# A change to a kernel

A Trainium2 kernel in Tile for eight cores. Each change is traced through the code before it is run; then its result is given, and at the end why.

## The inputs

From the reference program:

~~~python
kernel_name = 'mk_prb_d2_jaxref_r8_2454fa'
~~~

The reference program's inputs, by name, type and shape, before any split over the cores:

~~~text
L0_attn_x: bfloat16 [2, 1024, 128]
L0_attn_Wq: bfloat16 [128, 1024]
L0_attn_bq: bfloat16 [1024]
L0_attn_Wkv: bfloat16 [128, 256]
L0_attn_bkv: bfloat16 [256]
L0_attn_Wo: bfloat16 [1024, 128]
L0_ffn_router_w: bfloat16 [128, 14]
L0_ffn_w1: bfloat16 [14, 128, 256]
L0_ffn_b1: bfloat16 [14, 256]
L0_ffn_w2: bfloat16 [14, 256, 128]
L0_ffn_b2: bfloat16 [14, 128]
L1_attn_W_in: bfloat16 [128, 512]
L1_attn_W_delta: bfloat16 [256, 256]
L1_attn_b_delta: bfloat16 [256]
L1_attn_W_B: bfloat16 [256, 16]
L1_attn_W_C: bfloat16 [256, 16]
L1_attn_A_log: bfloat16 [256, 16]
L1_attn_D_param: bfloat16 [256]
L1_attn_W_out: bfloat16 [256, 128]
L1_ffn_gate_w: bfloat16 [8, 128]
L1_ffn_w1: bfloat16 [8, 512, 128]
L1_ffn_w2: bfloat16 [8, 128, 512]
~~~

## The kernel

This version passes the check below.

~~~python
import math
from contextlib import ExitStack
import numpy as np
import ml_dtypes
import concourse.bass as bass
from concourse import mybir
F32 = mybir.dt.float32
BF = mybir.dt.bfloat16
ALU = mybir.AluOpType
ACTF = mybir.ActivationFunctionType
AX = mybir.AxisListType
GROUPS = [list(range(8))]
ALL = ("core_a", "core_b", "hbm")
ORDERED = {mybir.EngineType.Activation, mybir.EngineType.DVE, mybir.EngineType.SP, mybir.EngineType.PE}
LNEXP = "natural_log_exp_and_others"
def input_shard_spec():
    return {
        "L0_attn_x": ("core_a", None, None),
        "L1_attn_W_delta": (None, ("core_b", "hbm")),
        "L1_attn_b_delta": (("core_b", "hbm"),),
        "L1_attn_A_log": (("core_b", "hbm"), None),
        "L1_attn_D_param": (("core_b", "hbm"),),
        "L1_ffn_w1": (ALL, None, None),
        "L1_ffn_w2": (ALL, None, None),
    }
def _tables():
    bf = ml_dtypes.bfloat16
    pos = np.arange(1024, dtype=np.float32)[:, None]
    inv = np.exp(-math.log(10000.0) * np.arange(0, 128, 2, dtype=np.float32) / 128)
    ang = pos * inv[None, :]
    pe = np.zeros((1024, 128), np.float32)
    pe[:, 0::2] = np.sin(ang)
    pe[:, 1::2] = np.cos(ang)
    peT = np.ascontiguousarray(pe.T)
    own = np.zeros((4, 128, 288), np.float32)
    for j in range(4):
        own[j, :, 0:256] = peT[:, j::4]
        own[j, :, 256:288] = np.arange(128)[:, None] <= 4 * np.arange(32)[None, :] + j
    mis = np.zeros((128, 248), np.float32)
    mis[:, 0:128] = np.eye(128)
    for d in range(8):
        mis[16 * d:16 * d + 16, 128 + 56 + d] = 1
    return dict(peT=peT.astype(bf), own=own.astype(bf), mis=mis.astype(bf))
def kernel(tc, ins, outs):
    nc = tc.nc
    T = {k: nc.inline_tensor(v, name="tab_" + k) for k, v in _tables().items()}
    V, S, G, PE = nc.vector, nc.scalar, nc.gpsimd, nc.tensor
    sy = nc.sync
    out = outs[0]
    cbd = [nc.dram_tensor(f"cbd{h}", [8 * 128], BF) for h in range(2)]
    ohd = nc.dram_tensor("ohd", [14 * 256], BF)
    with tc.tile_pool(name="w", bufs=1) as wp, tc.tile_pool(name="s", bufs=1) as sp, \
            tc.tile_pool(name="r", bufs=2) as rp, \
            tc.tile_pool(name="ps", bufs=5, space=bass.MemoryType.PSUM) as psp, \
            tc.tile_pool(name="pa", bufs=1, space=bass.MemoryType.PSUM) as pap:
        def ps(shape=(128, 512), dt=F32):
            return psp.tile(list(shape), dt, name="ps", tag="ps")
        main = ExitStack()
        main.enter_context(tc.block(name="main", schedule_with_timeline_sim=True))
        main.enter_context(tc.manual_schedule(engines=ORDERED))
        b_pe = PE.partition_id() // 4
        def table(name):
            tc.keep_in_program_order(S.preload_act_table_set(name))
        table(LNEXP)
        def load(name, shape, src, eng=None):
            t = wp.tile(list(shape), BF, name=name)
            (eng or sy).dma_start(out=t[:], in_=src)
            return t
        x = ins["L0_attn_x"]
        xk = wp.tile([128, 2, 4, 128], BF, name="xk")
        xkv = x[0, :, :].rearrange("(h p g) d -> h p g d", h=2, g=4)
        for h in range(2):
            sy.dma_start(out=xk[:, h, :, :], in_=xkv[h, :, :, :])
        mis = load("mis", (128, 248), T["mis"][:, :], S)
        rw = load("rw", (128, 14), ins["L0_ffn_router_w"][:, :], S)
        wkv = load("wkv", (128, 256), ins["L0_attn_Wkv"][:, :])
        wq = load("wq", (128, 1024), ins["L0_attn_Wq"][:, :])
        j_sy = sy.partition_id() % 4
        own = wp.tile([128, 288], BF, name="own")
        sy.dma_start(out=own[:], in_=T["own"][bass.ds(j_sy, 1), :, :])
        peT = load("peT", (128, 1024), T["peT"][:, :])
        w10 = load("w10", (128, 14, 256), ins["L0_ffn_w1"][:, :, :].rearrange("e d f -> d e f"))
        we1 = load("we1", (128, 4, 128), ins["L1_ffn_w1"][0, :, :].rearrange("(p c) d -> p c d", c=4))
        we2 = load("we2", (128, 512), ins["L1_ffn_w2"][0, :, :])
        bk = load("bk", (128, 1), ins["L0_attn_bkv"][0:128].rearrange("(d o) -> d o", o=1), G)
        bq = load("bq", (128, 8), ins["L0_attn_bq"][:].rearrange("(h d) -> d h", d=128), G)
        b1 = load("b1", (14, 256), ins["L0_ffn_b1"][:, :], G)
        b2 = load("b2", (14, 128), ins["L0_ffn_b2"][:, :], G)
        bv = load("bv", (128, 1), ins["L0_attn_bkv"][128:256].rearrange("(d o) -> d o", o=1), G)
        dpar = wp.tile([128, 1], BF, name="dpar")
        G.memset(dpar[:], 0.0)
        wout = wp.tile([128, 4, 128], BF, name="wout")
        wno = wp.tile([128, 2, 64], BF, name="wno")
        ident = mis[:, 0:128]
        mask = own[:, 256:288]
        eps = wp.tile([128, 1], F32, name="eps")
        V.memset(eps[:], 1e-5)
        nh = wp.tile([128, 1], F32, name="nh")
        V.memset(nh[:], -0.5)
        junk = wp.tile([128, 512], BF, name="junk")
        V.memset(junk[:], 0.0)
        warm = pap.tile([128, 512], F32, name="warm", tag="yp")
        for _ in range(8):
            PE.matmul(warm[:], lhsT=junk[:, 0:128], rhs=junk[:], start=True, stop=True)
        j_v = V.partition_id() % 4
        b_v = V.partition_id() // 4
        vv = sp.tile([128, 8, 132], BF, name="vv")
        V.memset(vv[:, :, 128:129], 1.0)
        identf = wp.tile([128, 128], F32, name="identf")
        G.tensor_copy(out=identf[:], in_=ident)
        rwf = sp.tile([128, 14], F32, name="rwf")
        G.tensor_copy(out=rwf[:], in_=rw[:])
        ohT = sp.tile([128, 256], BF, name="ohT")
        G.memset(ohT[:], 0.0)
        xo = sp.tile([128, 2, 128], BF, name="xo")
        bkf = sp.tile([128, 1], F32, name="bkf")
        G.tensor_copy(out=bkf[:], in_=bk[:])
        bvf = sp.tile([128, 1], F32, name="bvf")
        G.tensor_copy(out=bvf[:], in_=bv[:])
        bqf = sp.tile([128, 8], F32, name="bqf")
        G.tensor_copy(out=bqf[:], in_=bq[:])
        mvk = sp.tile([128, 2, 4, 2], F32, name="mvk")
        rsk = sp.tile([128, 2, 4], F32, name="rsk")
        kept = {}
        def once(name, shape, dt=F32):
            if name not in kept:
                kept[name] = sp.tile(shape, dt, name=name)
            return kept[name]
        def ln_stats(xs, mv, nm, gap=None):
            n = len(xs)
            st = once("st" + nm, [128, n, 6])
            for k in range(n):
                V.bn_stats(out=st[:, k, :], in_=xs[k])
            if gap:
                gap()
            for k in range(n):
                V.bn_aggr(out=mv[k], in_=st[:, k, :])
        def rstd_act(h):
            S.activation(out=rsk[:, h, :], in_=mvk[:, h, :, 1], func=ACTF.Ln, bias=eps[:, 0:1])
            S.activation(out=rsk[:, h, :], in_=rsk[:, h, :], func=ACTF.Exp, scale=-0.5)
        def ln_apply(o, xin, mean, rs, eng=V):
            eng.tensor_scalar(out=o, in0=xin, scalar1=mean, scalar2=rs, op0=ALU.subtract, op1=ALU.mult)
        xnk = sp.tile([128, 2, 4, 128], BF, name="xnk")
        xnT = sp.tile([128, 1024], BF, name="xnT")
        kT = sp.tile([128, 1024], BF, name="kT")
        xno = sp.tile([128, 2, 128], F32, name="xno")
        xnoTf = sp.tile([128, 2, 128], F32, name="xnoTf")
        xnoT = sp.tile([128, 256], BF, name="xnoT")
        def ln_norm(h, eng):
            for g in range(4):
                ln_apply(xnk[:, h, g, :], xk[:, h, g, :], mvk[:, h, g, 0:1], rsk[:, h, g:g + 1], eng)
        def ln_T(h):
            tp = ps((128, 4, 128), BF)
            for g in range(4):
                PE.transpose(tp[:, g, :], xnk[:, h, g, :], ident)
                if h == 0:
                    PE.matmul(warm[:, 0:128 if g < 3 else 512], lhsT=ident,
                              rhs=xnk[:, 0, 0 if g == 3 else g:g + 1, :].rearrange("p g d -> p (g d)"), start=True,
                              stop=True)
            o = xnT[:, h * 512:(h + 1) * 512].rearrange("d (p g) -> d g p", g=4)
            if h == 0:
                S.copy(out=o, in_=tp[:])
            else:
                V.tensor_copy(out=o, in_=tp[:])
        kps = {}
        def k_mm(h, eng):
            p = kps[h] = ps()
            sl = slice(h * 512, (h + 1) * 512)
            PE.matmul(p[:], lhsT=wkv[:, 0:128], rhs=xnT[:, sl], start=True, stop=eng is not S)
            if eng is S:
                PE.matmul(p[:], lhsT=ident, rhs=peT[:, sl], start=False, stop=True)
                S.activation(out=kT[:, sl], in_=p[:], func=ACTF.Identity, bias=bkf[:, 0:1])
        def k_out(h):
            sl = slice(h * 512, (h + 1) * 512)
            V.scalar_tensor_tensor(out=kT[:, sl], in0=kps[h][:], scalar=bkf[:, 0:1], in1=peT[:, sl], op0=ALU.add,
                                   op1=ALU.add)
        def v_mm(h):
            p = ps((128, 4, 128))
            for k in range(4):
                kb = 4 * h + k
                PE.matmul(p[:, k, :], lhsT=xnT[:, kb * 128:(kb + 1) * 128], rhs=wkv[:, 128:256], start=True, stop=True)
            S.copy(out=vv[:, 4 * h:4 * h + 4, 0:128], in_=p[:])
        qT = sp.tile([128, 8, 8, 32], BF, name="qT")
        def q_mm(hh, eng):
            p = ps((128, 2, 256))
            for k in range(2):
                h = hh * 2 + k
                PE.matmul(p[:, k, :], lhsT=wq[:, h * 128:(h + 1) * 128], rhs=xnoT[:], start=True, stop=eng is V)
                if eng is not V:
                    PE.matmul(p[:, k, :], lhsT=ident, rhs=own[:, 0:256], start=False, stop=True)
            for k in range(2):
                h = hh * 2 + k
                o = qT[:, h, :, :].rearrange("p g r -> p (g r)")
                if eng is V:
                    V.scalar_tensor_tensor(out=o, in0=p[:, k, :], scalar=bqf[:, h:h + 1], in1=own[:, 0:256],
                                           op0=ALU.add, op1=ALU.add)
                else:
                    S.activation(out=o, in_=p[:, k, :], func=ACTF.Identity, bias=bqf[:, h:h + 1])
        scale = 1.0 / math.sqrt(128)
        oT = sp.tile([128, 2, 8, 4, 32], BF, name="oT")
        zall = sp.tile([128, 4, 4], F32, name="zall")
        class Chunk:
            def __init__(self, c):
                self.c = c
                self.order = ([0, 1] if c > 1 else []) + [2 * c, 2 * c + 1] + list(range(2 if c > 1 else 0, 2 * c))
                self.left = {0: 0, 2: 0}
                for kb in self.order:
                    for blk in self.blocks(kb):
                        self.left[blk // 2 * 2] += 1
                self.seen = set()
                self.pend = []
                self.todo = list(self.order)
                self.oa = None
            def blocks(self, kb):
                return range(2 if kb == 2 * self.c + 1 else 0, 4)
            def score(self, n=1):
                c = self.c
                for _ in range(n):
                    kb = self.todo.pop(0)
                    off = 256 if kb == 2 * c + 1 else 0
                    p = ps()
                    PE.matmul(p[:, off:], lhsT=kT[:, kb * 128:(kb + 1) * 128],
                              rhs=qT[:, :, 2 * c + off // 256:2 * c + 2, :].rearrange("p h g r -> p g h r"),
                              start=True, stop=True)
                    pt = rp.tile([128, 512], BF, name="pt", tag="pt", bufs=8)
                    S.activation(out=pt[:, off:], in_=p[:, off:], func=ACTF.Exp, scale=scale)
                    if kb >= 2 * c:
                        v = pt[:, off:off + 256].rearrange("p (h r) -> p h r", h=8)
                        G.tensor_tensor(out=v, in0=v, in1=mask.unsqueeze(1).to_broadcast([128, 8, 32]), op=ALU.mult)
                    self.pend.append((kb, pt))
            def pv(self, n=1):
                if self.oa is None:
                    self.oa = pap.tile([128, 4, 256], F32, name="oa", tag="oa")
                for _ in range(n):
                    kb, pt = self.pend.pop(0)
                    for blk in self.blocks(kb):
                        bank = blk // 2 * 2
                        self.left[bank] -= 1
                        PE.matmul(self.oa[:, blk, 0:129], lhsT=pt[:, blk * 128:(blk + 1) * 128], rhs=vv[:, kb, 0:129],
                                  start=bank not in self.seen, stop=self.left[bank] == 0)
                        self.seen.add(bank)
            def norm(self):
                rz = rp.tile([128, 4, 1], F32, name="rz", tag="rz")
                V.reciprocal(out=rz[:], in_=self.oa[:, :, 128:129])
                self.on = rp.tile([128, 4, 128], BF, name="on", tag="on")
                V.tensor_tensor(out=self.on[:], in0=self.oa[:, :, 0:128], in1=rz[:].to_broadcast([128, 4, 128]),
                                op=ALU.mult)
                V.tensor_copy(out=zall[:, self.c, :], in_=self.oa[:, :, 128])
            def flip(self, eng=None):
                c = self.c
                p = ps((128, 4, 128), BF)
                for blk in range(4):
                    PE.transpose(p[:, blk, :], self.on[:, blk, :], ident)
                g0 = 2 * (c % 2)
                o = oT[:, c // 2, :, g0:g0 + 2, :].rearrange("p h g r -> p g h r")
                src = p[:].rearrange("p b (h r) -> p (b h) r", h=4).rearrange("p (g h) r -> p g h r", g=2)
                if eng is V:
                    for g in range(2):
                        V.tensor_scalar(out=o[:, g, :, :], in0=src[:, g, :, :], scalar1=bvf[:, 0:1], scalar2=None,
                                        op0=ALU.add)
                else:
                    S.activation(out=o, in_=src, func=ACTF.Identity, bias=bvf[:, 0:1])
        wr = sp.tile([128, 2], F32, name="wr")
        oh = sp.tile([128, 2, 14], F32, name="oh")
        ex = sp.tile([128, 2, 14], F32, name="ex")
        def route():
            lp = ps((128, 2, 14))
            for h in range(2):
                PE.matmul(lp[:, h, :], lhsT=xnoTf[:, h, :], rhs=rwf[:], start=h == 0, stop=h == 1)
            mx = sp.tile([128, 2, 1], F32, name="mx")
            V.reduce_max(out=mx[:], in_=lp[:], axis=AX.X)
            V.tensor_tensor(out=oh[:], in0=lp[:], in1=mx[:].to_broadcast([128, 2, 14]), op=ALU.is_ge)
            V.tensor_tensor(out=ex[:], in0=lp[:], in1=mx[:].to_broadcast([128, 2, 14]), op=ALU.subtract)
        def route_w():
            sm = sp.tile([128, 2], F32, name="sm")
            for h in range(2):
                S.activation(out=ex[:, h, :], in_=ex[:, h, :], func=ACTF.Exp, accum_out=sm[:, h:h + 1])
            return sm
        def route_T():
            op = ps((14, 2, 128))
            for h in range(2):
                PE.transpose(op[:, h, :], oh[:, h, :], identf[:])
            V.tensor_copy(out=ohT[0:14, :], in_=op[:].rearrange("p a b -> p (a b)"))
        msk = [sp.tile([128, 7, 256], BF, name=f"msk{k}") for k in range(2)]
        xm = [sp.tile([128, 7, 256], BF, name=f"xm{k}") for k in range(2)]
        def load_msk(k):
            sy.dma_start(out=msk[k][:].rearrange("p e t -> p (e t)"),
                         in_=ohd[1792 * k:1792 * k + 1792].rearrange("(o f) -> o f", o=1).to_broadcast([128, 1792]))
        hid = []
        def masks_pe(e, n):
            p = ps((128, 2, 256))
            for k in range(n):
                PE.matmul(p[:, k, :], lhsT=mis[:, e + k:e + k + 1].to_broadcast([128, 128]), rhs=ohT[:], start=True,
                          stop=True)
            V.tensor_tensor(out=xm[0][:, e:e + n, :], in0=p[:, 0:n, :],
                            in1=xnoT[:].unsqueeze(1).to_broadcast([128, n, 256]), op=ALU.mult)
        def masks(k, lo, n):
            V.tensor_tensor(out=xm[k][:, lo:lo + n, :], in0=msk[k][:, lo:lo + n, :],
                            in1=xnoT[:].unsqueeze(1).to_broadcast([128, n, 256]), op=ALU.mult)
        def ffn0_in(e):
            if not hid:
                hid.append(pap.tile([128, 2, 256], F32, name="hid", tag="yp"))
            for c in range(2):
                PE.matmul(hid[0][:, c, :], lhsT=w10[:, e, c::2], rhs=xm[e // 7][:, e % 7, :], start=(e + c == 0),
                          stop=(e + c == 14))
        def ffn0_bias():
            for c in range(2):
                PE.matmul(hid[0][:, c, :], lhsT=b1[:, c::2], rhs=ohT[0:14, :], start=False, stop=False)
        gm = [[sp.tile([128, 14, 128], BF, name=f"gm{c}{h}") for h in range(2)] for c in range(2)]
        gt = sp.tile([128, 2, 256], BF, name="gt")
        def ffn0_act():
            S.activation(out=gt[:], in_=hid[0][:], func=ACTF.Gelu)
        def ffn0_mask(c, h, ks=(0, 1)):
            sl = slice(h * 128, (h + 1) * 128)
            for k in ks:
                V.tensor_tensor(out=gm[c][h][:, 7 * k:7 * k + 7, :], in0=msk[k][:, :, sl],
                                in1=gt[:, c, sl].unsqueeze(1).to_broadcast([128, 7, 128]), op=ALU.mult)
        x1 = sp.tile([128, 2, 128], F32, name="x1")
        xn1Tf = sp.tile([128, 2, 128], F32, name="xn1Tf")
        xw = [128, 129]
        xn1T = [sp.tile([128, xw[h]], BF, name=f"xn1T{h}") for h in range(2)]
        xall = [sp.tile([128, 8, xw[h]], BF, name=f"xall{h}") for h in range(2)]
        xas = {}
        sms = {}
        def x1_moe(h, c, es=range(14)):
            if c + es[0] == 0:
                xas[h] = pap.tile([128, 128], F32, name="xmoe", tag="yp")
            p = xas[h]
            for e in es:
                PE.matmul(p[:], lhsT=gm[c][h][:, e, :], rhs=w20[:, e, c, :], start=(e == 0 and c == 0), stop=False)
            if c + es[-1] == 14:
                PE.matmul(p[:], lhsT=ohT[0:14, h * 128:(h + 1) * 128], rhs=b2[:], start=False, stop=True)
        def x1_wo(h):
            pw = pap.tile([128, 128], F32, name="xwo", tag="oa") if h else ps((128, 128))
            for k in range(8):
                PE.matmul(pw[:], lhsT=oT[:, h, k, :, :].rearrange("p g r -> p (g r)"), rhs=wo[:, k, :],
                          start=(k == 0), stop=(k == 7))
            xa = rp.tile([128, 128], F32, name="xa", tag="xa")
            sms[h] = (xa, pw)
        def x1_sum(h, gap=None):
            xa, pw = sms[h]
            V.tensor_tensor(out=xa[:], in0=pw[:], in1=xo[:, h, :], op=ALU.add)
            if gap:
                gap()
            V.scalar_tensor_tensor(out=x1[:, h, :], in0=xas[h][:], scalar=wr[:, h:h + 1], in1=xa[:],
                                   op0=ALU.mult, op1=ALU.add)
        def x1_norm(h, between=None, gap=None):
            mv = once(f"mvx{h}", [128, 2])
            if gap:
                gap()
            ln_stats([x1[:, h, :]], [mv[:]], f"x{h}", gap)
            if gap:
                gap()
            rs = once(f"rsx{h}", [128, 1])
            V.tensor_scalar(out=rs[:], in0=mv[:, 1:2], scalar1=1e-5, scalar2=None, op0=ALU.add)
            G.tensor_tensor(out=rs[:], in0=rs[:], in1=nh[:], op=ALU.pow)
            if between:
                between()
            xn = rp.tile([128, 128], F32, name="xn1", tag="xn1")
            ln_apply(xn[:], x1[:, h, :], mv[:, 0:1], rs[:, 0:1])
            xas[h] = xn
        def x1_send(h):
            tp = ps((128, 128))
            PE.transpose(tp[:], xas[h][:], identf[:])
            if h == 0:
                V.tensor_copy(out=xn1T[h][:, 0:128], in_=tp[:])
            else:
                S.copy(out=xn1T[h][:, 0:128], in_=tp[:])
            with tc.collective(replica_groups=GROUPS, shared_outs=[xall[h][:]], sems=1) as cc:
                (recv,) = cc.sems
                cc.remote_dma_broadcast_einops(xall[h][:], xn1T[h][:], remote_sem=recv, repeat="R p f -> S p R f")
                cc.wait_inc(recv, 16, acquire=[xall[h][:]])
            S.copy(out=xn1Tf[:, h, :], in_=tp[:])
        zin = sp.tile([128, 16], F32, name="zin")
        ones = sp.tile([128, 1], BF, name="ones")
        G.memset(ones[:], 1.0)
        flag = sp.tile([1, 1], mybir.dt.int32, name="flag")
        def guard_count():
            z = zall[:].rearrange("p a b -> p (a b)")
            G.tensor_scalar(out=zin[:], in0=z, scalar1=1e-30, scalar2=None, op0=ALU.is_gt)
            V.scalar_tensor_tensor(out=zin[:], in0=z, scalar=1e30, in1=zin[:], op0=ALU.is_lt, op1=ALU.mult,
                                   accum_out=xn1T[1][:, 128:129])
        def guard_sum():
            p = ps((1, 8))
            PE.matmul(p[:], lhsT=ones[:], rhs=xall[1][:, :, 128], start=True, stop=True)
            bad = sp.tile([1, 8], F32, name="bad")
            tot = sp.tile([1, 1], F32, name="tot")
            S.activation(out=bad[:], in_=p[:], func=ACTF.Copy, scale=-1.0, bias=2048.0, accum_out=tot[:])
            S.copy(out=flag[:], in_=tot[:])
        def attention_by_max():
            mrow = rp.tile([128, 128], F32, name="xa", tag="xa")
            mbig = rp.tile([128, 128], F32, name="xn1", tag="xn1")
            mk = rp.tile([128, 4, 32], BF, name="mk", tag="mk")
            V.tensor_copy(out=mk[:], in_=mask.unsqueeze(1).to_broadcast([128, 4, 32]))
            mp = ps((128, 128), BF)
            PE.transpose(mp[:], mk[:].rearrange("p h r -> p (h r)"), ident)
            V.tensor_copy(out=mrow[:], in_=mp[:])
            V.tensor_scalar(out=mbig[:], in0=mrow[:], scalar1=1.0, scalar2=3e38, op0=ALU.subtract, op1=ALU.mult)
            for blk in range(8):
                nk = (blk + 1) * 128
                parts = [(lo, min(512, nk - lo)) for lo in range(0, nk, 512)]
                for hq in range(2):
                    qb = rp.tile([128, 4, 32], BF, name="mk", tag="mk")
                    V.tensor_copy(out=qb[:], in_=qT[:, 4 * hq:4 * hq + 4, blk, :])
                    m2 = rp.tile([128, 2], F32, name="m2", tag="m2")
                    sc = []
                    for k, (lo, n) in enumerate(parts):
                        p = ps()
                        PE.matmul(p[:, 0:n], lhsT=qb[:].rearrange("p h r -> p (h r)"), rhs=kT[:, lo:lo + n], start=True,
                                  stop=True)
                        t = rp.tile([128, 512], F32, name="th", tag="a", bufs=5)
                        V.tensor_copy(out=t[:, 0:n], in_=p[:, 0:n])
                        if lo + n == nk:
                            V.tensor_tensor(out=t[:, n - 128:n], in0=t[:, n - 128:n], in1=mrow[:], op=ALU.mult)
                            V.tensor_tensor(out=t[:, n - 128:n], in0=t[:, n - 128:n], in1=mbig[:], op=ALU.add)
                        V.reduce_max(out=m2[:, k:k + 1], in_=t[:, 0:n], axis=AX.X)
                        sc.append(t)
                    m = m2[:, 0:1]
                    if len(parts) == 2:
                        V.tensor_tensor(out=m, in0=m, in1=m2[:, 1:2], op=ALU.max)
                    o = ps((128, 132))
                    for k, (lo, n) in enumerate(parts):
                        V.tensor_scalar(out=sc[k][:, 0:n], in0=sc[k][:, 0:n], scalar1=m, scalar2=None, op0=ALU.subtract)
                        e = rp.tile([128, 512], BF, name="pt", tag="pt", bufs=8)
                        S.activation(out=e[:, 0:n], in_=sc[k][:, 0:n], func=ACTF.Exp, scale=scale)
                        ep = ps((128, 4, 128), BF)
                        for i in range(n // 128):
                            PE.transpose(ep[:, i, :], e[:, i * 128:(i + 1) * 128], ident)
                        et = rp.tile([128, 512], BF, name="pt", tag="pt", bufs=8)
                        V.tensor_copy(out=et[:, 0:n], in_=ep[:, 0:n // 128, :].rearrange("p a b -> p (a b)"))
                        for i in range(n // 128):
                            PE.matmul(o[:, 0:129], lhsT=et[:, i * 128:(i + 1) * 128], rhs=vv[:, lo // 128 + i, 0:129],
                                      start=(lo + i == 0), stop=(lo + (i + 1) * 128 == nk))
                    rz = rp.tile([128, 1], F32, name="sm1", tag="sm1")
                    V.reciprocal(out=rz[:], in_=o[:, 128:129])
                    w = rp.tile([128, 128], BF, name="mk", tag="mk")
                    V.tensor_scalar(out=w[:], in0=o[:, 0:128], scalar1=rz[:, 0:1], scalar2=None, op0=ALU.mult)
                    wp_ = ps((128, 128), BF)
                    PE.transpose(wp_[:], w[:], ident)
                    S.activation(out=oT[:, blk // 4, 4 * hq:4 * hq + 4, blk % 4, :],
                                 in_=wp_[:].rearrange("p (h r) -> p h r", h=4), func=ACTF.Identity, bias=bvf[:, 0:1])
        def again():
            for d in (st, m1, hts, xas, sms, gst):
                d.clear()
            attention_by_max()
            for h in range(2):
                x1_moe(h, 0)
                x1_moe(h, 1)
                x1_wo(h)
                x1_sum(h)
                x1_norm(h)
                x1_send(h)
                gate_a(h)
                gate_b(h)
                gate_c(h)
                gate_d(h)
                moe_in(h)
                moe_rep(h)
                moe_xc(h)
                for e in range(8):
                    moe_l1(h, e)
                    moe_l2(h, e)
                moe_out(h)
            for h in range(2):
                pre_u(h)
                pre_uo(h)
                pre_delta(h)
                pre_bc(h)
                pre_du(h)
                pre_d(h)
                for i in range(8):
                    spread(h, i)
                    tile_a(h, i)
                    tile_b(h, i)
                    tile_scan(h, i)
                    if i:
                        tile_y(h, i - 1)
                tile_c(h, 7)
                tile_y(h, 7)
                mamba_out(h)
                final_mm(h)
                final_add(h)
        wall = sp.tile([128, 8, 1024], BF, name="wall")
        def expert_T():
            wtp = ps((128, 8, 128), BF)
            for c in range(4):
                PE.transpose(wtp[:, c, :], we1[:, c, :], ident)
            for c in range(4):
                PE.transpose(wtp[:, 4 + c, :], we2[:, c::4], ident)
            return wtp
        def send_experts(wtp):
            wt = sp.tile([128, 1024], BF, name="wt")
            wtpf = wtp[:].rearrange("p a b -> p (a b)")
            V.tensor_copy(out=wt[:], in_=wtpf)
            with tc.collective(replica_groups=GROUPS, shared_outs=[wall[:]], sems=1, stream="w") as cc:
                (recv,) = cc.sems
                cc.remote_dma_broadcast_einops(wall[:], wt[:], remote_sem=recv, repeat="R p f -> S p R f")
                cc.wait_inc(recv, 16, acquire=[wall[:]])
        nA = sp.tile([128, 8], F32, name="nA")
        winh = sp.tile([128, 256], BF, name="winh")
        wnoh = sp.tile([128, 2, 64], BF, name="wnoh")
        wbr = sp.tile([128, 2, 8, 16], BF, name="wbr")
        wcr = sp.tile([128, 2, 8, 16], BF, name="wcr")
        dD = sp.tile([128, 64], BF, name="dD")
        sel = sp.tile([64, 64, 16], BF, name="sel")
        self_ = sel[:].rearrange("p d n -> p (d n)")
        bdlf = sp.tile([64, 1], F32, name="bdlf")
        def ssm_consts():
            G.tensor_copy(out=bdlf[:], in_=bdl[:])
            S.activation(out=nA[:], in_=alog[:], func=ACTF.Exp)
            G.tensor_scalar(out=winh[:], in0=win[:], scalar1=0.5, scalar2=None, op0=ALU.mult)
            G.tensor_scalar(out=wnoh[:], in0=wno[:], scalar1=0.5, scalar2=None, op0=ALU.mult)
            G.tensor_copy(out=wbr[:], in_=wb[:].unsqueeze(2).to_broadcast([128, 2, 8, 16]))
            G.tensor_copy(out=wcr[:], in_=wc[:].unsqueeze(2).to_broadcast([128, 2, 8, 16]))
            G.tensor_tensor(out=dD[:], in0=mis[:, 0:64], in1=dpar[:, 0:1].to_broadcast([128, 64]), op=ALU.mult)
            G.tensor_scalar(out=nA[:], in0=nA[:], scalar1=-1.0, scalar2=None, op0=ALU.mult)
        G.tensor_copy(out=sel[:], in_=mis[0:64, 0:64].unsqueeze(2).to_broadcast([64, 64, 16]))
        st = {}
        def pre_u(h, mid=()):
            rhs = xall[h][:, :, 0:128].rearrange("p (b j) q -> p b q j", b=2)[:, bass.ds(b_pe, 1), :, :].rearrange(
                "p o q j -> p (o q) j")
            uT = rp.tile([128, 2, 512], BF, name="uT", tag="uT")
            uo = rp.tile([128, 512], BF, name="uo", tag="uo")
            if h == 1:
                table("silu_and_others")
            pm = []
            for c in range(3):
                p = ps()
                w = winh if h == 0 else win
                wn = wnoh if h == 0 else wno
                lw = w[:, c * 128:(c + 1) * 128] if c < 2 else wn[:].rearrange("p a b -> p (a b)")
                PE.matmul(p[:], lhsT=lw, rhs=rhs, start=True, stop=True)
                pm.append(p)
            o = [uT[:, 0, :], uT[:, 1, :], uo[:]]
            th = []
            for c in range(3):
                if h == 1:
                    S.activation(out=o[c], in_=pm[c][:], func=ACTF.Silu)
                else:
                    th.append(rp.tile([128, 512], F32, name="th", tag="a", bufs=5))
                    S.activation(out=th[c][:], in_=pm[c][:], func=ACTF.Tanh)
            for f in mid:
                f()
            if h == 0:
                def half(c):
                    V.scalar_tensor_tensor(out=o[c], in0=th[c][:], scalar=1.0, in1=pm[c][:], op0=ALU.add, op1=ALU.mult)
                half(0)
                half(1)
                st[h, "uo"] = lambda: half(2)
            table("softplus" if h == 0 else LNEXP)
            st[h] = dict(uo=uo, uT=uT, hs={})
        def pre_uo(h):
            if h == 0:
                st[h, "uo"]()
        def pre_delta(h, mid=None):
            s = st[h]
            pd = ps()
            for c in range(2):
                PE.matmul(pd[0:64, :], lhsT=wdl[:, c, :], rhs=s["uT"][:, c, :], start=(c == 0), stop=(c == 1))
            if mid:
                mid()
            if h == 0:
                s["dd"] = rp.tile([64, 2, 512], BF, name="dd", tag="dd")
                S.activation(out=s["dd"][:, 0, :], in_=pd[0:64, :], func=ACTF.Softplus, bias=bdlf[:, 0:1])
                table("exp_and_others")
                return
            e = rp.tile([64, 512], F32, name="spe", tag="spe", bufs=1)
            V.tensor_scalar(out=e[:], in0=pd[0:64, :], scalar1=bdl[:, 0:1], scalar2=40.0, op0=ALU.add, op1=ALU.min)
            S.activation(out=e[:], in_=e[:], func=ACTF.Exp)
            S.activation(out=e[:], in_=e[:], func=ACTF.Ln, bias=1.0)
            s["e"], s["pd"] = e, pd
        def pre_bc(h, qs=(0, 1)):
            s = st[h]
            if "bc" not in s:
                s["bc"] = rp.tile([128, 2, 512], BF, name="bc", tag="bc")
            bc = s["bc"]
            for q in qs:
                w = (wbr, wcr)[q]
                p = ps()
                for c in range(2):
                    PE.matmul(p[:], lhsT=w[:, c, :, :].rearrange("p a b -> p (a b)"), rhs=s["uT"][:, c, :],
                              start=(c == 0), stop=(c == 1))
                S.copy(out=bc[:, q, :], in_=p[:])
        def pre_d0(h):
            s = st[h]
            if h == 0:
                return
            s["dd"] = rp.tile([64, 2, 512], BF, name="dd", tag="dd")
            V.scalar_tensor_tensor(out=s["dd"][:, 0, :], in0=s["pd"][0:64, :], scalar=bdl[:, 0:1], in1=s["e"][:],
                                   op0=ALU.add, op1=ALU.max)
        def pre_d1(h):
            s = st[h]
            V.tensor_tensor(out=s["dd"][:, 1, :], in0=s["dd"][:, 0, :], in1=s["uo"][0:64, :], op=ALU.mult)
            s["dr"] = {}
        def pre_du(h):
            pre_d0(h)
            pre_d1(h)
        def spread(h, i):
            s = st[h]
            if i < 2:
                for k in range(2):
                    p = ps()
                    PE.matmul(p[:], lhsT=self_[:, i * 128:(i + 1) * 128], rhs=s["dd"][:, k, :], start=True, stop=True)
                    if k == 0:
                        a = rp.tile([128, 512], F32, name="a", tag="a", bufs=5)
                        S.activation(out=a[:], in_=p[:], func=ACTF.Exp, scale=nA[:, i:i + 1])
                        s[i] = a
                    else:
                        s["dr"][i] = p
            else:
                dr = rp.tile([128, 2, 512], BF, name="dr", tag="drt", bufs=8)
                s["dr"][i] = dr
                sy.dma_start(out=dr[:], in_=s["dd"][8 * i:8 * i + 8, :, :].rearrange("d k t -> d (k t)").unsqueeze(
                    1).to_broadcast([8, 16, 1024]))
        def pre_d(h):
            yp = pap.tile([128, 512], F32, name="yp", tag="yp")
            PE.matmul(yp[64:128, :], lhsT=dD[:], rhs=st[h]["uo"][:], start=True, stop=False)
            st[h]["yp"] = yp
        def tile_a(h, i):
            s = st[h]
            if i not in s:
                a = rp.tile([128, 512], F32, name="a", tag="a", bufs=5)
                S.activation(out=a[:], in_=s["dr"][i][:, 0, :], func=ACTF.Exp, scale=nA[:, i:i + 1])
                s[i] = a
        def tile_b(h, i):
            s = st[h]
            bb = rp.tile([128, 512], BF, name="bb", tag="bb", bufs=4)
            if i < 2:
                V.tensor_tensor(out=bb[:], in0=s["dr"][i][:], in1=s["bc"][:, 0, :], op=ALU.mult)
            else:
                G.tensor_tensor(out=bb[:], in0=s["dr"][i][:, 1, :], in1=s["bc"][:, 0, :], op=ALU.mult)
            s[i] = (s[i], bb)
        def tile_scan(h, i, mid=None):
            s = st[h]
            a, bb = s[i]
            hs = rp.tile([128, 512], BF, name="hs", tag="hs", bufs=9)
            V.tensor_tensor_scan(out=hs[:], data0=a[:], data1=bb[:],
                                 initial=0.0 if h == 0 else st[0]["hs"][i][:, 511:512], op0=ALU.mult, op1=ALU.add)
            s["hs"][i] = hs
            if mid:
                mid()
            if i:
                tile_c(h, i - 1)
        def tile_c(h, i):
            s = st[h]
            hc = rp.tile([128, 512], BF, name="hc", tag="hc", bufs=5)
            (G if i in (2, 4, 5, 6) else V).tensor_tensor(out=hc[:], in0=s["hs"][i][:], in1=s["bc"][:, 1, :], op=ALU.mult)
            s[i] = hc
        def busy(n, t=junk):
            w = ps()
            for _ in range(n):
                PE.matmul(w[:], lhsT=ident, rhs=t[:], start=True, stop=True)
        def tile_y(h, i, keep=0):
            if keep:
                busy(keep, st[h][i])
            PE.matmul(st[h]["yp"][64:128, :], lhsT=mis[:, 128 + 56 - 8 * i:128 + 120 - 8 * i], rhs=st[h][i][:],
                      start=False, stop=(i == 7))
        ys = [sp.tile([128, 8, 128], BF, name=f"ys{h}") for h in range(2)]
        yr = [sp.tile([128, 8, 128], BF, name=f"yr{h}") for h in range(2)]
        for h in range(2):
            G.memset(ys[h][64:128, :, :], 0.0)
        def mamba_out(h):
            s = st[h]
            V.tensor_tensor(out=ys[h][64:128, :, :].rearrange("p (b j) q -> p b q j", b=2)[:, bass.ds(b_v, 1), :, :].rearrange(
                "p o q j -> p (o q) j"),
                            in0=s["yp"][64:128, :].rearrange("p (q j) -> p q j", j=4),
                            in1=s["uo"][64:128, :].rearrange("p (q j) -> p q j", j=4), op=ALU.mult)
            with tc.collective(replica_groups=GROUPS, shared_outs=[yr[h][64:128, :, :]], sems=1) as cc:
                (recv,) = cc.sems
                inc = cc.remote_dma_broadcast_einops(yr[h][64:128, :, :], ys[h][64:128, :, :], remote_sem=recv,
                                                     rearrange="R P S F -> S P R F")
                cc.wait_inc(recv, inc, acquire=[yr[h][64:128, :, :]])
        cbT = [sp.tile([8, 128], BF, name=f"cbT{h}") for h in range(2)]
        cbr = [sp.tile([128, 8, 128], BF, name=f"cbr{h}") for h in range(2)]
        gwf = sp.tile([128, 8], F32, name="gwf")
        gst = {}
        def gate_w():
            gp = ps((128, 8), BF)
            PE.transpose(gp[:], gw[:], mis[0:8, 0:8])
            S.copy(out=gwf[:], in_=gp[:])
        def gate_a(h):
            lp = ps((128, 8))
            PE.matmul(lp[:], lhsT=xn1Tf[:, h, :], rhs=gwf[:], start=True, stop=True)
            lg = rp.tile([128, 8], F32, name="lg", tag="lg")
            S.copy(out=lg[:], in_=lp[:])
            gst[h] = lg
        def gate_ops(h):
            lg = gst[h]
            t8 = rp.tile([128, 8], F32, name="t8", tag="t8")
            ge = rp.tile([128, 8], F32, name="ge", tag="ge")
            sm = rp.tile([128, 1], F32, name="sm1", tag="sm1")
            V.max(out=t8[:], in_=lg[:])
            yield
            V.tensor_scalar(out=ge[:], in0=lg[:], scalar1=t8[:, 1:2], scalar2=None, op0=ALU.is_ge)
            yield
            V.tensor_scalar(out=lg[:], in0=lg[:], scalar1=t8[:, 0:1], scalar2=None, op0=ALU.subtract)
            S.activation(out=lg[:], in_=lg[:], func=ACTF.Exp)
            yield
            V.tensor_tensor(out=ge[:], in0=ge[:], in1=lg[:], op=ALU.mult)
            yield
            V.reduce_sum(out=sm[:], in_=ge[:], axis=AX.X)
            yield
            V.reciprocal(out=sm[:], in_=sm[:])
            yield
            V.tensor_scalar(out=ge[:], in0=ge[:], scalar1=sm[:, 0:1], scalar2=None, op0=ALU.mult)
            gst[h] = (ge, lg)
            yield
        def gate_b(h):
            gst[h, "ops"] = gate_ops(h)
            for _ in range(3):
                next(gst[h, "ops"])
        def gate(h):
            next(gst[h, "ops"])
        def gate_c(h):
            for _ in gst[h, "ops"]:
                pass
        def gate_d(h):
            op = ps((8, 128))
            PE.transpose(op[:], gst[h][0][:], identf[:])
            S.copy(out=cbT[h][:], in_=op[:])
        xc = [sp.tile([128, 8, 128], BF, name=f"xc{h}") for h in range(2)]
        def moe_in(h):
            sy.dma_start(out=cbd[h][:].rearrange("(e t) -> e t", e=8), in_=cbT[h][:])
        def moe_rep(h):
            sy.dma_start(out=cbr[h][:].rearrange("p e t -> p (e t)"),
                         in_=cbd[h][:].rearrange("(o f) -> o f", o=1).to_broadcast([128, 1024]))
        def moe_xc(h):
            V.tensor_tensor(out=xc[h][:], in0=cbr[h][:], in1=xn1T[h][:, 0:128].unsqueeze(1).to_broadcast([128, 8, 128]),
                            op=ALU.mult)
        m1 = {}
        hts = {}
        def moe_l1(h, e):
            p = ps((128, 4, 128))
            for c in range(4):
                PE.matmul(p[:, c, :], lhsT=wall[:, e, c * 128:(c + 1) * 128], rhs=xc[h][:, e, :], start=True, stop=True)
            ht = rp.tile([128, 4, 128], BF, name="ht", tag="ht", bufs=3)
            S.activation(out=ht[:], in_=p[:], func=ACTF.Relu)
            hts[h, e] = ht
        def moe_l2(h, e):
            if h not in m1:
                m1[h] = ps((128, 128)) if h else pap.tile([128, 4, 256], F32, name="m1", tag="oa")
                if not h:
                    m1[h] = m1[h][:, 0, 0:128]
            for c in range(4):
                PE.matmul(m1[h] if not h else m1[h][:], lhsT=hts[h, e][:, c, :], rhs=wall[:, e, 512 + c * 128:512 + (c + 1) * 128],
                          start=(e == 0 and c == 0), stop=(e == 7 and c == 3))
        base = sp.tile([128, 2, 128], F32, name="base")
        on = sp.tile([128, 2, 128], BF, name="own_out")
        oall = [sp.tile([128, 8, 128], BF, name=f"oall{h}") for h in range(2)]
        def moe_out(h):
            V.tensor_tensor(out=base[:, h, :], in0=m1[h] if not h else m1[h][:], in1=x1[:, h, :], op=ALU.add)
        ov = out[:, :, :].rearrange("b (h q j) d -> h q b j d", h=2, j=4)
        fin = {}
        def final_mm(h):
            fin[h] = p = ps((128, 128))
            for r in range(8):
                PE.matmul(p[:], lhsT=yr[h][64:128, r, :], rhs=wout[64:128, r % 4, :], start=(r == 0), stop=(r == 7))
        def final_add(h):
            V.tensor_tensor(out=on[:, h, :], in0=fin[h][:], in1=base[:, h, :], op=ALU.add)
            with tc.collective(replica_groups=GROUPS, shared_outs=[oall[h][:]], sems=1, stream="w") as cc:
                (recv,) = cc.sems
                cc.remote_dma_broadcast_einops(oall[h][:], on[:, h, :], remote_sem=recv, repeat="R p f -> S p R f")
                cc.wait_inc(recv, 16, acquire=[oall[h][:]])
            for b in range(2):
                (S if b * h else sy).dma_start(out=ov[h, :, b, :, :], in_=oall[h][:, 4 * b:4 * b + 4, :])
        def fill(n):
            w = pap.tile([128, 512], F32, name="warm", tag="yp")
            for _ in range(n):
                PE.matmul(w[:], lhsT=junk[:, 0:128], rhs=junk[:], start=True, stop=True)
        mvo = sp.tile([128, 2, 2], F32, name="mvo")
        rso = sp.tile([128, 2], F32, name="rso")
        for h in range(2):
            ln_stats([xk[:, h, g, :] for g in range(4)], [mvk[:, h, g, :] for g in range(4)], f"k{h}")
            rstd_act(h)
        V.tensor_copy(out=mvo[:], in_=mvk[:, :, bass.ds(j_v, 1), :].rearrange("p h o s -> p h (o s)"))
        ln_norm(0, V)
        ln_T(0)
        V.tensor_copy(out=rso[:], in_=rsk[:, :, bass.ds(j_v, 1)].rearrange("p h o -> p (h o)"))
        tpos = []
        for k in range(2):
            ln_apply(xno[:, k, :], xk[:, k, bass.ds(j_v, 1), :].rearrange("p o d -> p (o d)"), mvo[:, k, 0:1],
                     rso[:, k:k + 1])
            tpo = ps((128, 128))
            PE.transpose(tpo[:], xno[:, k, :], identf[:])
            tpos.append(tpo)
        PE.matmul(warm[:], lhsT=ident, rhs=xnk[:, 0, :, :].rearrange("p g d -> p (g d)"), start=True, stop=True)
        for k in range(2):
            V.tensor_copy(out=xnoTf[:, k, :], in_=tpos[k][:])
        for k in range(2):
            S.copy(out=xnoT[:, k * 128:(k + 1) * 128], in_=tpos[k][:])
        ln_norm(1, G)
        route()
        V.tensor_copy(out=xo[:], in_=xk[:, :, bass.ds(j_v, 1), :].rearrange("p h o d -> p h (o d)"))
        k_mm(0, S)
        route_T()
        sy.dma_start(out=ohd[:].rearrange("(e t) -> e t", e=14), in_=ohT[0:14, :])
        sy.dma_start(out=dpar[0:64, :], in_=ins["L1_attn_D_param"][:].rearrange("(d o) -> d o", o=1))
        win = load("win", (128, 256), ins["L1_attn_W_in"][:, 0:256])
        for k in range(2):
            sy.dma_start(out=wno[:, k, :], in_=ins["L1_attn_W_in"][:, bass.ds(j_sy * 64 + 256 * k, 64)])
        load_msk(1)
        load_msk(0)
        w20 = load("w20", (128, 14, 2, 128), ins["L0_ffn_w2"][:, :, :].rearrange("e (p c) d -> p e c d", c=2))
        wo = load("wo", (128, 8, 128), ins["L0_attn_Wo"][:, :].rearrange("(h d) e -> d h e", d=128))
        wdl = load("wdl", (128, 2, 64), ins["L1_attn_W_delta"][:, :].rearrange("(c k) m -> k c m", c=2))
        bdl = load("bdl", (64, 1), ins["L1_attn_b_delta"][:].rearrange("(d o) -> d o", o=1))
        wb = load("wb", (128, 2, 16), ins["L1_attn_W_B"][:, :].rearrange("(c k) m -> k c m", c=2))
        wc = load("wc", (128, 2, 16), ins["L1_attn_W_C"][:, :].rearrange("(c k) m -> k c m", c=2))
        alog = load("alog", (128, 8), ins["L1_attn_A_log"][:, :].rearrange("(i d) n -> (d n) i", i=8))
        sy.dma_start(out=wout[64:128, :, :], in_=ins["L1_attn_W_out"][:, :].rearrange("(j k) m -> k j m", j=4))
        gw = load("gw", (8, 128), ins["L1_ffn_gate_w"][:, :])
        c0, c1, c2, c3 = Chunk(0), Chunk(1), Chunk(2), Chunk(3)
        sm = route_w()
        q_mm(0, S)
        masks_pe(0, 2)
        masks_pe(2, 2)
        q_mm(1, V)
        masks_pe(4, 2)
        ffn0_in(0)
        ffn0_in(1)
        q_mm(2, S)
        masks_pe(6, 1)
        ffn0_in(2)
        ffn0_in(3)
        q_mm(3, V)
        v_mm(0)
        for e in range(4, 7):
            ffn0_in(e)
        ln_T(1)
        c0.score(2)
        c1.score(2)
        k_mm(1, None)
        ffn0_bias()
        V.reciprocal(out=wr[:], in_=sm[:])
        masks(1, 0, 3)
        masks(1, 3, 4)
        k_out(1)
        c1.score(1)
        ffn0_in(7)
        c1.score(1)
        table("gelu_and_others")
        ffn0_in(8)
        ffn0_in(9)
        c0.pv(2)
        c0.norm()
        for e in range(10, 14):
            ffn0_in(e)
        ffn0_act()
        table("exp_and_others")
        c1.pv(4)
        c0.flip()
        c2.score(2)
        ffn0_mask(0, 0)
        c1.norm()
        x1_moe(0, 0)
        ffn0_mask(1, 0)
        c1.flip()
        c2.score(1)
        x1_moe(0, 1)
        x1_wo(0)
        v_mm(1)
        c2.score(1)
        x1_sum(0)
        c2.score(2)
        c3.score(1)
        c2.pv(4)
        x1_norm(0, lambda: ffn0_mask(0, 1, (0,)))
        ffn0_mask(0, 1, (1,))
        c3.score(1)
        c2.pv(2)
        x1_send(0)
        c2.norm()
        c3.score(2)
        wtp = expert_T()
        c3.score(2)
        send_experts(wtp)
        ssm_consts()
        c2.flip(V)
        c3.pv(2)
        gate_w()
        c3.score(1)
        c3.pv(1)
        c3.score(1)
        ffn0_mask(1, 1)
        c3.pv(3)
        gate_a(0)
        c3.pv(2)
        gate_b(0)
        pre_u(0, (c3.norm,))
        x1_moe(1, 0)
        c3.flip(V)
        x1_moe(1, 1, range(7))
        pre_delta(0)
        x1_moe(1, 1, range(7, 14))
        x1_wo(1)
        pre_uo(0)
        pre_d1(0)
        for i in range(2, 5):
            spread(0, i)
        x1_sum(1, lambda: gate(0))
        pre_bc(0, (0,))
        spread(0, 0)
        def rest0():
            pre_bc(0, (1,))
            tile_b(0, 0)
            gate_d(0)
            moe_in(0)
        x1_norm(1, rest0, lambda: gate(0))
        guard_count()
        x1_send(1)
        spread(0, 1)
        for i in range(5, 8):
            spread(0, i)
        moe_rep(0)
        busy(3)
        tile_scan(0, 0)
        tile_b(0, 1)
        tile_a(0, 2)
        tile_b(0, 2)
        gate_a(1)
        gst[1, "ops"] = gate_ops(1)
        tile_a(0, 3)
        tile_b(0, 3)
        pre_d(0)
        busy(4)
        tile_scan(0, 1, lambda: gate(1))
        gate(1)
        gate(1)
        tile_a(0, 4)
        tile_b(0, 4)
        gate(1)
        tile_scan(0, 2, lambda: gate(1))
        gate(1)
        pre_u(1)
        busy(4)
        tile_scan(0, 3)
        gate(1)
        def gate1():
            gate_d(1)
            moe_in(1)
        pre_delta(1, gate1)
        moe_rep(1)
        busy(3)
        moe_xc(0)
        tile_a(0, 5)
        tile_b(0, 5)
        moe_l1(0, 0)
        tile_scan(0, 4)
        tile_y(0, 0)
        tile_a(0, 6)
        tile_b(0, 6)
        pre_du(1)
        for i in range(2, 8):
            spread(1, i)
        pre_bc(1, (0,))
        moe_l1(0, 1)
        moe_l2(0, 0)
        tile_scan(0, 5)
        tile_y(0, 1)
        tile_a(0, 7)
        tile_b(0, 7)
        pre_bc(1, (1,))
        spread(1, 0)
        moe_l1(0, 2)
        moe_l2(0, 1)
        tile_y(0, 2)
        tile_scan(0, 6)
        spread(1, 1)
        tile_y(0, 3)
        moe_l1(0, 3)
        moe_l2(0, 2)
        tile_scan(0, 7)
        tile_a(1, 2)
        tile_b(1, 2)
        moe_l1(0, 4)
        moe_l2(0, 3)
        tile_y(0, 4)
        tile_b(1, 0)
        tile_b(1, 1)
        tile_c(0, 7)
        tile_scan(1, 0)
        tile_a(1, 3)
        tile_b(1, 3)
        moe_xc(1)
        tile_y(0, 5)
        tile_y(0, 6)
        moe_l1(0, 5)
        moe_l2(0, 4)
        tile_y(0, 7)
        steps = [(0, 6), (0, 7)] + [(1, e) for e in range(8)]
        l2 = [(0, 5)]
        def moe_step():
            if steps:
                moe_l1(*steps[0])
                l2.append(steps.pop(0))
            if len(l2) > 1 or (l2 and not steps):
                moe_l2(*l2.pop(0))
        for i in range(1, 8):
            if i < 5:
                tile_a(1, i + 3)
                tile_b(1, i + 3)
            if i < 6:
                moe_step()
            if i == 2:
                pre_d(1)
            if i > 2:
                tile_y(1, i - 3)
            tile_scan(1, i)
            if i < 6:
                moe_step()
            if i == 1:
                mamba_out(0)
            if i == 4:
                moe_out(0)
            if i == 6:
                final_mm(0)
        tile_c(1, 7)
        final_add(0)
        tile_y(1, 5)
        while l2:
            moe_step()
        tile_y(1, 6)
        tile_y(1, 7)
        mamba_out(1)
        moe_out(1)
        guard_sum()
        final_mm(1)
        final_add(1)
        main.close()
        fv = nc.values_load(flag[0:1, 0:1], min_val=0, max_val=16384)
        with tc.If(fv > 0):
            again()
~~~

## The check

Each version is built for the chip and then run in the instruction-level simulator with its race detector on. The run must end, and the outputs must be finite and agree with the reference within bounds. A version can fail by a data race, a semaphore race, a deadlock, NaN or inf, wrong values, a read of memory that it has not written, or a refusal by the build. The simulator fills memory that was never written with NaN and refuses most reads of bytes that still belong to an earlier tile. Tile gives a tile its slot at its first write; tiles of one tag take their slots in the order in which the code first writes them, while other ready work may be reordered; a deadlock over slots is found when the kernel is built.

## Change 1, to the kernel above

~~~diff
--- before.py
+++ after.py
@@ -456,12 +456,11 @@
                 gate_d(h)
                 moe_in(h)
                 moe_rep(h)
+            for h in range(2):
                 moe_xc(h)
                 for e in range(8):
                     moe_l1(h, e)
                     moe_l2(h, e)
-                moe_out(h)
-            for h in range(2):
                 pre_u(h)
                 pre_uo(h)
                 pre_delta(h)
@@ -738,25 +737,19 @@
             hts[h, e] = ht
         def moe_l2(h, e):
             if h not in m1:
-                m1[h] = ps((128, 128)) if h else pap.tile([128, 4, 256], F32, name="m1", tag="oa")
-                if not h:
-                    m1[h] = m1[h][:, 0, 0:128]
+                m1[h] = ps((128, 128))[:] if h else pap.tile([128, 4, 256], F32, name="m1", tag="oa")[:, 0, 0:128]
             for c in range(4):
-                PE.matmul(m1[h] if not h else m1[h][:], lhsT=hts[h, e][:, c, :], rhs=wall[:, e, 512 + c * 128:512 + (c + 1) * 128],
-                          start=(e == 0 and c == 0), stop=(e == 7 and c == 3))
-        base = sp.tile([128, 2, 128], F32, name="base")
+                PE.matmul(m1[h], lhsT=hts[h, e][:, c, :], rhs=wall[:, e, 512 + c * 128:512 + (c + 1) * 128],
+                          start=(e == 0 and c == 0), stop=False)
         on = sp.tile([128, 2, 128], BF, name="own_out")
         oall = [sp.tile([128, 8, 128], BF, name=f"oall{h}") for h in range(2)]
-        def moe_out(h):
-            V.tensor_tensor(out=base[:, h, :], in0=m1[h] if not h else m1[h][:], in1=x1[:, h, :], op=ALU.add)
         ov = out[:, :, :].rearrange("b (h q j) d -> h q b j d", h=2, j=4)
         fin = {}
         def final_mm(h):
-            fin[h] = p = ps((128, 128))
             for r in range(8):
-                PE.matmul(p[:], lhsT=yr[h][64:128, r, :], rhs=wout[64:128, r % 4, :], start=(r == 0), stop=(r == 7))
+                PE.matmul(m1[h], lhsT=yr[h][64:128, r, :], rhs=wout[64:128, r % 4, :], start=False, stop=(r == 7))
         def final_add(h):
-            V.tensor_tensor(out=on[:, h, :], in0=fin[h][:], in1=base[:, h, :], op=ALU.add)
+            V.tensor_tensor(out=on[:, h, :], in0=m1[h], in1=x1[:, h, :], op=ALU.add)
             with tc.collective(replica_groups=GROUPS, shared_outs=[oall[h][:]], sems=1, stream="w") as cc:
                 (recv,) = cc.sems
                 cc.remote_dma_broadcast_einops(oall[h][:], on[:, h, :], remote_sem=recv, repeat="R p f -> S p R f")
@@ -876,24 +869,24 @@
         send_experts(wtp)
         ssm_consts()
         c2.flip(V)
+        gate_w()
         c3.pv(2)
-        gate_w()
         c3.score(1)
+        gate_a(0)
         c3.pv(1)
         c3.score(1)
+        gate_b(0)
         ffn0_mask(1, 1)
         c3.pv(3)
-        gate_a(0)
-        c3.pv(2)
-        gate_b(0)
-        pre_u(0, (c3.norm,))
+        pre_u(0, (lambda: c3.pv(2),))
         x1_moe(1, 0)
+        x1_moe(1, 1, range(7))
+        c3.norm()
+        pre_delta(0)
+        pre_uo(0)
         c3.flip(V)
-        x1_moe(1, 1, range(7))
-        pre_delta(0)
         x1_moe(1, 1, range(7, 14))
         x1_wo(1)
-        pre_uo(0)
         pre_d1(0)
         for i in range(2, 5):
             spread(0, i)
@@ -999,30 +992,27 @@
             if i < 5:
                 tile_a(1, i + 3)
                 tile_b(1, i + 3)
-            if i < 6:
-                moe_step()
             if i == 2:
                 pre_d(1)
             if i > 2:
                 tile_y(1, i - 3)
+            if i < 6:
+                moe_step()
             tile_scan(1, i)
-            if i < 6:
+            if i < 5:
                 moe_step()
             if i == 1:
                 mamba_out(0)
-            if i == 4:
-                moe_out(0)
-            if i == 6:
+            if i == 5:
                 final_mm(0)
         tile_c(1, 7)
-        final_add(0)
         tile_y(1, 5)
-        while l2:
-            moe_step()
         tile_y(1, 6)
         tile_y(1, 7)
+        final_add(0)
         mamba_out(1)
-        moe_out(1)
+        while l2 or steps:
+            moe_step()
         guard_sum()
         final_mm(1)
         final_add(1)
~~~

### Trace

1. Hunks in order.
   - `again()`: the first `for h` loop now ends at `moe_rep(h)`. A second loop starts at `moe_xc(h)`, and `moe_out(h)` is gone.
   - `moe_l2`: `m1[h]` is stored as an access pattern in both cases (tag "ps" for h=1, tag "oa" for h=0), and `stop=False` throughout.
   - `base`, `moe_out` and the `fin[h]` tile go. `final_mm` accumulates into `m1[h]` with `start=False`, and `final_add` adds `m1[h]` and `x1`.
   - Attention 3 region: `gate_w`, `gate_a(0)` and `gate_b(0)` move up. `c3.pv(2)` becomes the `mid` of `pre_u(0)`. `c3.norm`, `pre_delta(0)`, `pre_uo(0)` and `c3.flip(V)` are reordered.
   - Last loop: `tile_y` precedes the first `moe_step`, the second step runs only for `i < 5`, and `final_mm(0)` runs at i=5. `final_add(0)` follows `tile_y(1, 7)`, and the drain loop tests `l2 or steps`.

2. Is any removed name still used? `base` and `moe_out` occurred only in the removed lines, and `fin[h]` only in `final_mm`/`final_add`; the remaining `fin = {}` is inert. `m1[h]` is a sliced pattern of [128,128] in both branches, so `PE.matmul(m1[h], ...)` and `in0=m1[h]` have matching shapes.

3. Does every step of experts reach `m1` before its reader? At entry `steps` holds 10 entries and `l2=[(0,5)]`.
   - i=1: first call does l1(0,6), l2(0,5); second does l1(0,7), l2(0,6).
   - i=2: l1(1,0), l2(0,7); then l1(1,1), l2(1,0).
   - i=3: l1(1,2), l2(1,1); l1(1,3), l2(1,2).
   - i=4: l1(1,4), l2(1,3); l1(1,5), l2(1,4).
   - i=5: one call, l1(1,6), l2(1,5).
   
   Left over: `steps=[(1,7)]`, `l2=[(1,6)]`. The drain does l1(1,7), l2(1,6), then l2(1,7) alone. The old test `while l2` would also have ended there. `final_mm(0)` at i=5 follows l2(0,7) of i=2, and `final_mm(1)` follows the drain. All eight experts of each half are in.

4. Are the bits right for the joined group? The first matmul has `start=(e == 0 and c == 0)`; the Trainium skill's PSUM page says this clears the bits of the whole bank on the written quadrants and overwrites. The later 31 and the eight of `final_mm` have no start, so they add on all 128 columns and 128 partitions. Does another group set start in that bank meanwhile? For h=0 the tile is [128,4,256] F32, 4096 bytes, two banks under "oa" with one slot, and only the slice `[:, 0, 0:128]` is written. For h=1 a "ps" tile fills its own bank. Nobody else shares either, and `r == 7` gives the stop before `final_add` reads.

5. Is the mixture of contraction sizes a collision? `final_mm` uses `yr[h][64:128, ...]`, K=64 at row 64, while `moe_l2` uses K=128. The PSUM page warns of writes from different row tiles into one bank. Those need to run concurrently on disjoint rows of the array; a full 128-row matmul occupies rows 64–127 too, so the two are not disjoint row tiles of one tiling mode. The eight of `final_mm` share one row tile. The Tensor page says matmuls start and end in program order, and for both halves other full-height matmuls (l1 and l2 of later experts, or `guard_sum`) separate the two kinds. The page's hazard is not formed.

6. Slot lifetime of "oa": first writes go c0, c1, c2, c3, xwo (h=1), m1(0). c3's tile is last read in `c3.norm()`, before `x1_wo(1)`; xwo is read in `x1_sum(1)`, before `moe_l2(0, 0)`. m1(0) now lives to `final_add(0)`, and no later main line takes "oa". In `again()`, `x1_wo(1)` takes "oa" in the first loop. Had `moe_l2(0)` stayed there with its reader moved to the second loop, the slot would block; the split puts xwo before m1(0).

7. Slot lifetime of "ps", five slots. m1(1) lives from i=2 to `final_add(1)`. With it live come one l1 tile at a time and `guard_sum`'s tile: at most a few. In `again()`, h=1 keeps m1(1) while `pre_u` takes 3 tiles (4 in all), `pre_delta` holds `pd` to `pre_du`, with one `pre_bc` tile beside it (3), and `spread` leaves at most two. No count reaches six.

8. The attention region. Scores of c3: 1+1+2+2+1+1 = 8; pv: 2+1+3+2 = 8. Pending before each pv is 6, then 5, then 5, then 2, so no pop is empty. The last pv runs inside `pre_u(0)`, and `c3.norm()` comes after that call, so Z and values are complete. "oa" is not rewritten between. `c3.flip(V)` follows norm and precedes `x1_wo(1)`, which reads `oT` half 1.

9. Could the new order hang Vector or PE? PE order: pm(3), pv(2), x1_moe(1,0), x1_moe(1,1) first seven, pd, flip, last seven, wo. Vector order: half(0), half(1), norm, half(2), flip. pd waits for half(0) and half(1), which need Tanh of pm. norm needs pv. flip's transposes need norm. Every wait points backward. "ps" live: pm[2], pd, flip's tile: three. `x1_moe(1, 1, range(7))` reads gm of `ffn0_mask(1, 1)`, still earlier, and its "yp" tile follows the last read of xmoe(0) in `x1_sum(0)`.

10. The gate: `gate_w()` writes `gwf` before `gate_a(0)`; `xn1Tf[:, 0, :]` was written in `x1_send(0)`. `gate_b` makes three `next` calls, one Exp under `exp_and_others`, which also has Tanh. `softplus` is loaded after `mid`, and `pre_delta` returns to `exp_and_others` before spread's Exp. The other four gate steps (one in `x1_sum`, three in `x1_norm`) are unchanged, so `gate_d(0)` finds the tuple.

11. Mamba tail: `tile_y(1, i-3)` at i=3 reads hc(1,0), made in `tile_scan(1, 1)`; at i=7 it reads hc(1,4), made in scan 5. yp(1) begins at i=2, after `mamba_out(0)` at i=1 read yp(0). `final_mm(0)` at i=5 reads `yr[0]`, acquired by `wait_inc(recv, inc, ...)`. "ht" has 3 slots; l1(k) needs l2(k-3), which is earlier.

12. `final_add`: one PSUM input, one SBUF input, both F32 from partition 0. `x1[:, h, :]` is not rewritten after `x1_sum(h)`. The "w" stream keeps send_experts, final_add(0), final_add(1), and the other keeps x1_send(0), x1_send(1), mamba_out(0), mamba_out(1). In `again()`, each `xc[h]` still follows `moe_rep(h)`, and `m1` is cleared first.

13. Weighing: no fault was found. The riskiest new access is `final_mm` adding into `m1[h]`. It closes on `start=(e == 0 and c == 0)` plus the drain `while l2 or steps`, with `stop=(r == 7)` before the read. Residual doubt is in the mixed row heights in one bank and in the schedule of `again()`. The forecast is a pass.

Verdict before the run: it passes the check (chance of passing: 88 in 100).

### Result

The version passed the check.

## Why change 1 passed

A near version deadlocked:

~~~text
concourse.bass_interp.DeadlockException: Deadlock detected!
Tile xwo_2189 (needed by I-2190, InstMatmult from kernel.py::336) is waiting for a slot of tag 'oa' of pool 'pa' (bufs=1); all of that tag's slots are held by m1_2077.
If the tiles on a line above must be live at the same time, raise bufs= for their tag or give some of them another tag.
Core 0, ins I-2191, InstMatmult from kernel.py::336 deadlocked waiting for instruction I-2190, InstMatmult from kernel.py::336 to start in instruction I-2191
Core 0, ins I-2192, InstMatmult from kernel.py::336 deadlocked waiting for instruction I-2191, InstMatmult from kernel.py::336 to start in instruction I-2192
[cut]
~~~

From that version to this one:

~~~diff
--- before.py
+++ after.py
@@ -457,9 +457,9 @@
                 moe_in(h)
                 moe_rep(h)
+            for h in range(2):
                 moe_xc(h)
                 for e in range(8):
                     moe_l1(h, e)
                     moe_l2(h, e)
-            for h in range(2):
                 pre_u(h)
                 pre_uo(h)
~~~

The place most likely to break is tag "oa" inside `again()`. Pool `pa` has `bufs=1`, so a second "oa" tile cannot take its slot until the last access to the first has been made; the code and the message both give the `bufs=1`.

Change 1 makes `m1[0]`, an "oa" tile, live longer. `moe_out(h)` used to read it within the same trip of the first loop, before `x1_wo(1)` took "oa" for `xwo`. Now its last accesses are `final_mm(0)`, which adds to it, and `final_add(0)`, which reads it; both stand in the second loop.

The near version left `moe_xc`, `moe_l1` and `moe_l2` in the first loop. Trip h=0 filled m1, trip h=1 reached `x1_wo(1)`, and the reader that would free the slot stood further on. Its message says exactly this: `xwo_2189`, needed by I-2190, waits for a slot of 'oa' while "all of that tag's slots are held by m1_2077". That it is m1 of h=0 follows from the code, since h=1 takes a "ps" tile.

This version puts `for h in range(2):` before `moe_xc(h)`. Both `x1_wo` calls, and the `x1_sum(1)` that reads xwo, then precede the first write of m1(0), and `final_add(0)` follows with no "oa" request between. The build finds the near fault, so no program reaches a chip.

The trace in hindsight. The forecast was right. Step 6 decided it: it names the hang the near version met, "Had `moe_l2(0)` stayed there with its reader moved to the second loop, the slot would block", and closes it by the split loop. Step 13 ranks `final_mm` into `m1[h]` as the riskiest access instead, though the near run shows the slot was the tighter spot.

The recounts hold: c3 scores 8 and pv 8, pending 6, 5, 5, 2; gate steps 3 and 4; the drain ends with l2(1,7).

The pass settles the doubt about the schedule of `again()` as far as the build goes. The mixed row heights of step 5 are settled for the simulator only; on a chip, not run.

To carry over. When a change moves the last reader of a PSUM tile to a later loop, list every request for that tag between its first write and the new reader, in the rarely run fallback path as well as the main one; with one buffer, a request in between deadlocks the build whenever the new reader must wait for work behind that request.
